# A change to a kernel

A Trainium2 kernel in raw Bass. Each change is traced through the code before it is run; then its result is given, and at the end why.

## The inputs

From the reference program:

~~~python
kernel_name = 'mk_vit_tower_cls_d1_tok_img1024_r4_9d7a92'
~~~

The reference program's inputs, by name, type and shape:

~~~text
x: float32 [64, 96, 96, 3]
cls_tok: float32 [1, 1, 256]
L0_tok_W_proj: float32 [256, 768]
L0_tok_b_proj: float32 [256]
L0_tok_pos_emb: float32 [36, 256]
L0_attn_W_qkv: float32 [256, 768]
L0_attn_b_qkv: float32 [768]
L0_attn_W_out: float32 [256, 256]
L0_attn_b_out: float32 [256]
L0_ffn_w1: float32 [1024, 256]
L0_ffn_conv_w: float32 [1024, 1, 3]
L0_ffn_conv_b: float32 [1024]
L0_ffn_w2: float32 [256, 1024]
~~~

## The kernel

This version passes the check below. Parts that the changes do not touch are left out, as marked.

~~~python
from contextlib import ExitStack
import numpy as np
import concourse.bass as bass
from concourse import mybir
F32 = mybir.dt.float32
BF16 = mybir.dt.bfloat16
ALU = mybir.AluOpType
ACT = mybir.ActivationFunctionType
AX = mybir.AxisListType
IMAGES, SIDE, CHANNELS = 64, 96, 3
PATCH = 16
GRID = SIDE // PATCH
TOKENS = GRID * GRID + 1
E = 256
HEADS = 16
DH = E // HEADS
HIDDEN = 1024
PATCH_DIM = PATCH * PATCH * CHANNELS
STRIP = PATCH * CHANNELS
LN_EPS = 1e-5
QUANT_EPS = 1e-5
QUANT_MAX = 127.0
ATTN_SCALE = E ** -0.5
ROUND = 12582912.0
P = 128
GI = 16
GROUPS = IMAGES // GI
GT = GI * TOKENS
HALF = GT // 2
HI = GI // 2
TILES = -(-GT // P)
ROWS = [min(P, GT - t * P) for t in range(TILES)]
BAND = GI * GRID
PC = PATCH_DIM // P
EC = E // P
HC = HIDDEN // P
PAIRS = GI // 2
SPAN = 64 + TOKENS
HH = HEADS // 2
TRI = 3
TK = TRI * TOKENS
NTRI = -(-HEADS // TRI)
DV = DH + 1
PITCH = TOKENS + 1
BANK = 512
XFILLS = 2 * PC
QFILLS = 8
C_ID, C_ONE = 0, P
# ... lines 49 to 54 left out
def constants():
    c = np.zeros((P, C_ALL), np.float32)
    c[:, C_ID:C_ID + P] = np.eye(P)
    c[:, C_ONE:C_ONE + P] = 1.0
    for h in range(HEADS):
# ... lines 60 to 66 stand in the diff
    av_filled=PAIRS, rec=PAIRS, o_ready=PAIRS, ot_filled=PAIRS, ot_evac=PAIRS,
    op_filled=TILES, h1=TILES, stats2=TILES, mv2=TILES, var2=1, rstd2=1, xn2=TILES, am2=TILES,
    clip1=1, inv1=1, sc1=1, q1s=TILES, q1=TILES, q1t_filled=TILES, q1t_evac=TILES, dg1=TILES, rb_filled=TILES,
    rbc=1, g_filled=HC, hs=HC, acc0=HC, acc1=HC, acc2=HC, u=HC, mag=HC, amax=HC, amt_filled=1, am3=2, clip2=1, inv2=1,
    sc2=1, dg2=TILES, sb_filled=TILES, us=HC, q2=HC, y_filled=HC, out_ready=TILES, out_stored=16 * TILES,
)
CREDIT = dict(out_ready=1, out_stored=1)
def build(nc, x, cls_tok, w_proj, b_proj, pos, w_qkv, b_qkv, w_out, b_out, w1, conv_w, conv_b, w2, consts, out):
    ctx = ExitStack()
    with ctx:
        def sb(name, shape, dt=F32):
            return ctx.enter_context(nc.sbuf_tensor(name, shape, dt))
        def sem(name):
            return ctx.enter_context(nc.semaphore(name))
        cst = sb("cst", [P, C_ALL])
        ident, ones = cst[:, C_ID:C_ID + P], cst[:, C_ONE:C_ONE + P]
        identb = sb("identb", [P, P], BF16)
        wpT = sb("wpT", [P, PC, E])
        wqkv = sb("wqkv", [P, EC, 3 * E])
        wout = sb("wout", [P, EC, E])
        t1 = sb("t1", [P, EC, HIDDEN], BF16)
# ... lines 88 to 93 left out
        table = sb("table", [P, TILES, E])
        wstat = sb("wstat", [P, 12])
        xr = sb("xr", [BAND, GRID, PATCH_DIM])
        patT = sb("patT", [P, PC, GT])
        h0 = sb("h0", [P, TILES, E])
# ... lines 99 to 103 left out
        kT = sb("kT", [P, EC, GT])
        kb = sb("kb", [P, EC, GI, HH, TOKENS])
        v = sb("v", [P, TILES, E])
        vblk = sb("vblk", [TK, GI, HEADS, DV])
# ... lines 108 to 116 left out
        oT = xlnT
        h1 = sb("h1", [P, TILES, E])
        st2 = sb("st2", [P, TILES, 6])
        mv2 = sb("mv2", [P, TILES, 2])
        small2 = sb("small2", [P, 7, TILES])
        xn2 = sb("xn2", [P, TILES, E])
# ... lines 123 to 129 stand in the diff
        amax = sb("amax", [P, GT])
        small3 = sb("small3", [P, 4, TILES])
        q2 = sb("q2", [P, HC, GT], BF16)
        pt37 = xn2[0:TOKENS, 0:2, :]
        q2_flat = q2[:, :, :].rearrange("p c n -> p (c n)")
        wp_raw = q2_flat.bitcast(F32)[:, 0:2 * PATCH_DIM].rearrange("p (m k) -> p m k", m=2)
        w1_raw = region[:, 0:HC * E]
        w2_raw = region[:, HC * E:2 * HC * E]
        tern1 = q2_flat[:, 0:HC * E]
        tern2 = q2_flat[:, HC * E:2 * HC * E]
        ps = ctx.enter_context(nc.psum_tensor("ps", [P, 8 * BANK], F32))
        def bank(b, n=1):
            return ps[:, b * BANK:(b + n) * BANK]
        held = sem("held")
        vscr = nc.dram_tensor("vscr", [GT, E], F32).ap()
        tscr = nc.dram_tensor("tscr", [GT, E], F32).ap()
        S = {name: sem(name) for name in PER_GROUP}
# ... lines 147 to 212 stand in the diff
        @block.sync
        def _(sp):
# ... lines 215 to 241 stand in the diff
                sp.dma_start(vscr[0:full].rearrange("(t p) e -> p t e", p=P), v[:, 0:TILES - 1, :])\
                    .then_inc(S["v_stored"], 16)
                sp.dma_start(vscr[full:GT], v[0:ROWS[-1], TILES - 1, :]).then_inc(S["v_stored"], 16)
                if not first:
                    sp.wait_ge(S["av_filled"], upto("av_filled", g, 0))
                    sp.sem_inc(held, 1)
                sp.wait_ge(S["v_stored"], upto("v_stored", g))
                for h in range(HEADS):
                    sp.dma_start(vblk[slot(h) * TOKENS:(slot(h) + 1) * TOKENS, :, h, 0:DH],
                                 vscr[:, h * DH:(h + 1) * DH].rearrange("(b k) d -> k b d", k=TOKENS))\
                        .then_inc(S["vblk"], 16)
            def outputs(g):
                for t in range(TILES):
# ... lines 255 to 268 stand in the diff
            sp.wait_ge(S["out_stored"], upto("out_stored", GROUPS - 1))
        @block.gpsimd
        def _(pool):
            for dst in (mv1[:, :, :], mv2[:, :, :], small2[:, :, :], small3[:, :, :]):
# ... lines 273 to 286 stand in the diff
                pool.tensor_scalar(small1[:, 0, :], mv1[:, :, 1], LN_EPS, 0.0, ALU.add, ALU.add).then_inc(S["var1"], 1)
# ... lines 288 to 294 stand in the diff
            def rstd2(g, _):
                pool.wait_ge(S["mv2"], upto("mv2", g))
                pool.sem_inc(held, 1)
                pool.tensor_scalar(small2[:, 0, :], mv2[:, :, 1], LN_EPS, 0.0, ALU.add, ALU.add).then_inc(S["var2"], 1)
# ... lines 299 to 306 stand in the diff
            act.dma_start(pt37[0:1, 0, :], cls_tok.rearrange("a b e -> (a b) e")).then_inc(ld_tab, 16)
            act.dma_start(pt37[1:TOKENS, 0, :], pos).then_inc(ld_tab, 16)
            act.dma_start(pt37[1:TOKENS, 1, :],
                          b_proj.rearrange("(a e) -> a e", a=1).to_broadcast([TOKENS - 1, E])).then_inc(ld_tab, 16)
            act.dma_start(bqk[:, :], b_qkv[0:2 * E].rearrange("(m p) -> p m", p=P),
                          allow_slow_non_contiguous=True).then_inc(ld_small, 16)
            act.dma_start(bv[:, :], b_qkv[2 * E:3 * E].rearrange("(a e) -> a e", a=1).to_broadcast([P, E]))\
                .then_inc(ld_small, 16)
# ... lines 315 to 336 stand in the diff
                act.activation(dst[:, 3 * w:3 * w + 3],
                               bank(4 + f % 2)[:, 0:3 * BAND].rearrange("p (w b h) -> p w b h", w=3, b=GI),
                               ACT.Copy).then_inc(S["xt_evac"], 1)
            def turn1(g, t):
# ... lines 341 to 378 left out
                    turn_quant(g, t)
            def turn_quant(g, t):
# ... lines 381 to 399 stand in the diff
                    act.wait_ge(S["amax"], upto("amax", g, c - 2))
                act.activation(acc[:, c % 3].rearrange("p (b n) -> p b n", b=GI), taps(c, 1), ACT.Identity,
                               bias=cb[:, c:c + 1], scale=cw[:, c, 1:2]).then_inc(S["acc0"], 1)
            def conv(g, c):
                act.wait_ge(S["acc2"], upto("acc2", g, c + 1))
# ... lines 405 to 417 stand in the diff
                n = src.shape[0]
                idt = ident if src.dtype == F32 else identb
                return pe.transpose(dst, src, idt[0:n, 0:n])
            pe.wait_ge(ld_cst, 16)
            pe.wait_ge(ld_wp, 16)
            for k in range(3):
                for a in range(2):
                    for m in range(EC):
                        c = 2 * k + a
                        ins = transpose(bank(k)[:, a * E + m * P:a * E + (m + 1) * P],
# ... lines 428 to 436 stand in the diff
                    ins = transpose(bank(4 + f % 2)[:, k * BAND:(k + 1) * BAND],
                                    xr[:, 3 * w + k, c * P:(c + 1) * P])
                ins.then_inc(S["xt_filled"], 1)
            def patch(g, t):
                if t == 0:
                    pe.wait_ge(wpt_ready, 3)
                    pe.wait_ge(S["xt_evac"], upto("xt_evac", g))
                if t >= 2:
                    pe.wait_ge(S["h0_added"], upto("h0_added", g, t - 1))
                r = ROWS[t]
                for c in range(PC):
                    ins = pe.matmul(bank(6 + t % 2)[0:r, 0:E], patT[:, c, t * P:t * P + r], wpT[:, c, :],
                                    start=(c == 0), stop=(c == PC - 1))
                ins.then_inc(S["patch_filled"], 1)
            def turn1(g, t):
# ... lines 452 to 455 left out
                for m in range(EC):
                    ins = transpose(bank(4 + t % 2)[:, m * P:m * P + r], xn1[0:r, t, m * P:(m + 1) * P])
                ins.then_inc(S["xnt_filled"], 1)
# ... lines 459 to 465 stand in the diff
                for k in range(EC):
                    ins = pe.matmul(bank(4 + i % 2)[:, 0:HALF], wqkv[:, k, m * P:(m + 1) * P],
                                    xlnT[:, k, n * HALF:(n + 1) * HALF], start=(k == 0), stop=(k == EC - 1))
                ins.then_inc(S["qk_filled"], 1)
            def vals(g, t):
# ... lines 471 to 475 left out
                for k in range(EC):
                    ins = pe.matmul(bank(6 + t % 2)[0:r, 0:E], xlnT[:, k, t * P:t * P + r], wqkv[:, k, 2 * E:3 * E],
                                    start=(k == 0), stop=(k == EC - 1))
                ins.then_inc(S["v_filled"], 1)
            def sbank(p):
# ... lines 481 to 487 stand in the diff
                if p == 1:
                    pe.wait_ge(S["out_ready"], upto("out_ready", g, 0))
                if p >= 2:
                    pe.wait_ge(S["sub"], upto("sub", g, p - 1))
                for m in range(EC):
                    for i in range(2):
                        img = 2 * p + i
                        w = 64 if i == 0 else TOKENS
                        ins = pe.matmul(bank(sbank(p) + m)[64 * i:64 * i + w, 0:HALF],
                                        qT[:, m, img * TOKENS:img * TOKENS + w],
                                        kb[:, m, img].rearrange("p h k -> p (h k)"), start=True, stop=True)
# ... lines 499 to 504 stand in the diff
                for j in range(NTRI):
                    a = triple_start(j) * TOKENS
                    ins = transpose(bank(4 + j // 3)[0:TK, (j % 3) * SPAN:(j % 3 + 1) * SPAN], flat[0:SPAN, a:a + TK])
                ins.then_inc(S["pt_filled"], 1)
            def values(g, p):
# ... lines 510 to 516 left out
                for j in range(NTRI):
                    h, n = TRI * j, min(TRI, HEADS - TRI * j)
                    for i in range(2):
                        w = 64 if i == 0 else TOKENS
                        ins = pe.matmul(bank(6)[64 * i:64 * i + w, h * DV:(h + n) * DV],
# ... lines 522 to 524 left out
                ins.then_inc(S["av_filled"], 1)
            def turn_out(g, p):
# ... lines 527 to 544 stand in the diff
                r = ROWS[t]
# ... lines 546 to 571 stand in the diff
                pe.wait_ge(S["amax"], upto("amax", g))
                for t in range(TILES):
                    ins = transpose(bank(0, 2)[0:ROWS[t], t * P:(t + 1) * P], amax[:, t * P:t * P + ROWS[t]])
                ins.then_inc(S["amt_filled"], 1)
            def row_scale2(g, t):
                row_scale(g, t, 2, "dg2", "sb_filled")
            def down(g, c):
                pe.wait_ge(S["q2"], upto("q2", g, c + 1))
                for t in range(TILES):
                    r = ROWS[t]
# ... lines 582 to 590 stand in the diff
                    for c in range(HC):
                        ins = transpose(bank(1 + m).bitcast(BF16)[:, c * P:(c + 1) * P],
# ... lines 593 to 626 stand in the diff
                    .then_inc(S["h0_added"], 1)
                dve.wait_ge(S["h0_added"], upto("h0_added", g, t + 1))
                dve.bn_stats(st1[0:r, t, :], h0[0:r, t, :]).then_inc(S["stats1"], 1)
                dve.wait_ge(S["stats1"], upto("stats1", g, t + 1))
                dve.sem_inc(held, 1)
                dve.bn_aggr(mv1[0:r, t, :], st1[0:r, t, :]).then_inc(S["mv1"], 1)
            def norm1(g, t):
                r = ROWS[t]
                if t == 0:
                    dve.wait_ge(S["rstd1"], upto("rstd1", g))
                dve.tensor_scalar(xn1[0:r, t, :], h0[0:r, t, :], mv1[0:r, t, 0:1], small1[0:r, 1, t:t + 1],
                                  ALU.subtract, ALU.mult).then_inc(S["xn1"], 1)
# ... lines 639 to 671 left out
            def project(g, t):
                r = ROWS[t]
                dve.wait_ge(S["op_filled"], upto("op_filled", g, t + 1))
# ... lines 675 to 681 stand in the diff
                dve.wait_ge(S["stats2"], upto("stats2", g, t + 1))
                dve.sem_inc(held, 1)
                dve.bn_aggr(mv2[0:r, t, :], st2[0:r, t, :]).then_inc(S["mv2"], 1)
            def norm2(g, t):
                r = ROWS[t]
                if t == 0:
# ... lines 688 to 693 stand in the diff
            def quant_scales(g, sm, top, a, names, wcol):
                clip, inv, sc = names
                dve.tensor_scalar(sm[:, a + 1, :], top, QUANT_EPS, None, ALU.max).then_inc(S[clip], 1)
                dve.wait_ge(S[clip], upto(clip, g))
                dve.reciprocal(sm[:, a + 4, :], sm[:, a + 1, :]).then_inc(S[inv], 1)
                dve.tensor_scalar(sm[:, a + 3, :], sm[:, a + 1, :], 1.0 / QUANT_MAX, wstat[:, wcol:wcol + 1],
                                  ALU.mult, ALU.mult)
                dve.wait_ge(S[inv], upto(inv, g))
                dve.tensor_scalar(sm[:, a + 2, :], sm[:, a + 4, :], QUANT_MAX, None, ALU.mult).then_inc(S[sc], 1)
# ... lines 703 to 708 stand in the diff
                if t >= 2:
                    dve.wait_ge(S["q1t_filled"], upto("q1t_filled", g, t - 1))
                dve.tensor_scalar(q1[0:r, t % 2, :], xn2[0:r, t, :], ROUND, None, ALU.subtract)\
                    .then_inc(S["q1"], 1)
            def hidden(g, c):
                if c == 0:
                    dve.wait_ge(S["rbc"], upto("rbc", g))
# ... lines 716 to 722 stand in the diff
                    .then_inc(S["hs"], 1)
            def conv(g, c):
                a = acc[:, c % 3].rearrange("p (b n) -> p b n", b=GI)
# ... lines 726 to 737 left out
            def scale2(g, _):
# ... lines 739 to 752 left out
                dve.tensor_scalar(small3[:, 2, :], small3[:, 2, :], QUANT_MAX, None, ALU.mult)\
                    .then_inc(S["sc2"], 1)
            def quant2(g, c):
# ... lines 756 to 797 stand in the diff
                for half in range(2):
# ... lines 799 to 807 stand in the diff
    import concourse.bacc as _bacc
    from concourse.bass_utils import run_bass_kernel_spmd as _run
# ... lines 810 to 812 left out
    for name, a in given:
        arrays[f"in_{name}_dram"] = a
        args.append(nc.dram_tensor(f"in_{name}_dram", a.shape, mybir.dt.from_np(a.dtype), kind="ExternalInput").ap())
    args.append(nc.dram_tensor("out_0_dram", (IMAGES, TOKENS, E), F32, kind="ExternalOutput").ap())
# ... lines 817 to 819 left out
~~~

## The check

Each version is built for the chip and then run in the instruction-level simulator with its race detector on. The run must end, and the outputs must be finite and agree with the reference within bounds. A version can fail by a data race, a semaphore race, a deadlock, NaN or inf, wrong values, a read of memory that it has not written, or a refusal by the build. The simulator fills memory that was never written with NaN and refuses most reads of bytes that still belong to an earlier tile.

## Change 1, to the kernel above

~~~diff
--- before.py
+++ after.py
@@ -60,7 +60,7 @@
         c[slot(h) * TOKENS:(slot(h) + 1) * TOKENS, C_SUM + h] = 1.0
     return c
 PER_GROUP = dict(
-    x_loaded=16 * GRID, xt_filled=XFILLS, xt_evac=XFILLS, patch_filled=TILES, h0_added=TILES,
+    x_left=8 * GRID, x_right=8 * GRID, xt_filled=XFILLS, xt_evac=XFILLS, patch_filled=TILES, h0_added=TILES,
     stats1=TILES, mv1=TILES, var1=1, rstd1=1, xn1=TILES, h0b=TILES, xnt_filled=TILES, xnt_evac=TILES,
     qk_filled=QFILLS, qk_evac=QFILLS, kb0=16 * HEADS, kb1=16 * HEADS, v_filled=TILES, v_ready=TILES, v_stored=32, vblk=16 * HEADS,
     s_filled=PAIRS, mx=PAIRS, sub=PAIRS, probs=PAIRS, pt_filled=PAIRS, pt_evac=PAIRS,
@@ -123,7 +123,7 @@
         xn1 = xn2
         q1 = sb("q1", [P, 2, E], BF16)
         q1T = sb("q1T", [P, EC, GT], BF16)
-        diag = sb("diag", [P, 2, P])
+        diag = sb("diag", [P, TILES, P])
         rbc = sb("rbc", [P, GT])
         hs = sb("hs", [P, 2, GI * PITCH + 2])
         acc = sb("acc", [P, 3, GT])
@@ -147,66 +147,83 @@
         def upto(name, g, n=None):
             k = PER_GROUP[name]
             return g * k + (k if n is None else n) + CREDIT.get(name, 0)
-        ld_cst, ld_wp, ld_w, ld_small, ld_tab, ld_w12 = (sem(n) for n in (
-            "ld_cst", "ld_wp", "ld_w", "ld_small", "ld_tab", "ld_w12"))
+        ld_cst, ld_wp, ld_w, ld_small, ld_tab, ld_w1, ld_w2 = (sem(n) for n in (
+            "ld_cst", "ld_wp", "ld_w", "ld_small", "ld_tab", "ld_w1", "ld_w2"))
         tab_sum, tab_stored, tab_loaded, tab_zero = (sem(n) for n in ("tab_sum", "tab_stored", "tab_loaded", "tab_zero"))
-        cleared, wpt_filled, wpt_ready = sem("cleared"), sem("wpt_filled"), sem("wpt_ready")
-        w_abs, w_tot, w_step, tern, ternT_filled, ternT_ready = (sem(n) for n in (
-            "w_abs", "w_tot", "w_step", "tern", "ternT_filled", "ternT_ready"))
+        cleared, kb_cleared, wpt_filled, wpt_ready = (sem(n) for n in (
+            "cleared", "kb_cleared", "wpt_filled", "wpt_ready"))
+        w_abs, w_tot, w_mean, w_inv, w1_step, w2_step, tern, ternT_filled, ternT_ready = (sem(n) for n in (
+            "w_abs", "w_tot", "w_mean", "w_inv", "w1_step", "w2_step", "tern", "ternT_filled", "ternT_ready"))
         identb_ready, vones, bv_scaled = sem("identb_ready"), sem("vones"), sem("bv_scaled")
         x_v = x.rearrange("(g b) (hp i) (wp j) c -> g wp (b hp) i (j c)", b=GI, i=PATCH, j=PATCH)
         out_v = out.rearrange("(g b) n e -> g (b n) e", b=GI)
-        MID = []
-        for s in range(PAIRS + 3):
-            MID += [(k, s - d) for k, d in (("scores", 0), ("turn_probs", 1), ("values", 2), ("turn_out", 3))
-                    if 0 <= s - d < PAIRS]
-        MID += [("project", t) for t in range(TILES)]
+        def pairs_of(t):
+            return -(-(t * P + ROWS[t]) // (2 * TOKENS))
+        def mid_order(with_front):
+            order = []
+            for s in range(PAIRS + 4):
+                order += [("project", t) for t in range(TILES) if pairs_of(t) + 3 == s]
+                order += [(k, s - d) for k, d in (("scores", 0), ("turn_probs", 1), ("values", 2), ("turn_out", 3))
+                          if 0 <= s - d < PAIRS]
+                if s == 0:
+                    order += [("qk_late", 6), ("qk_late", 7)] + [("residual", t) for t in range(TILES)]
+                if with_front and s >= PAIRS + 1:
+                    f = 4 * (s - PAIRS - 1)
+                    order += [("pixels", i) for i in range(f, f + 4)]
+            return order
         def back_order(with_front):
-            first = [("pixels", i) for i in range(XFILLS)] + [("patch", 0), ("patch", 1)]
-            front = {0: [("patch", 2)], 1: [("patch", 3)], 2: [("patch", 4), ("rstd1", 0)],
-                     3: [("norm1", t) for t in range(TILES)], 4: [("turn1", t) for t in range(TILES)],
-                     5: [("qk", 0), ("qk", 1)], 6: [("qk", 2), ("qk", 3)], 7: [("qk", 4), ("qk", 5)],
-                     8: [("qk", 6), ("qk", 7)]}
-            order = [("rstd2", 0)] + (first if with_front else [])
-            order += [("norm2", t) for t in range(TILES)] + [("scale1", 0)]
-            order += [("quant1", t) for t in range(TILES)] + [("row_scale1", t) for t in range(TILES)] + [("rbc", 0)]
+            order = [("load_silu", 0), ("rstd2", 0)] + [("norm2", t) for t in range(TILES)] + [("scale1", 0)]
+            order += [("diag1", t) for t in range(TILES)]
+            order += [("patch", 0), ("patch", 1)]
+            order += [("row_scale1", t) for t in range(TILES)]
+            order += [("embed", 0), ("quant1", 0), ("quant1", 1), ("embed", 1), ("quant1", 2), ("quant1", 3),
+                      ("rbc", 0), ("patch", 2), ("quant1", 4), ("expand", 0), ("expand", 1), ("patch", 3)]
+            front = {0: [("embed", 2), ("patch", 4)], 1: [("embed", 3)], 2: [("embed", 4), ("rstd1", 0)],
+                     3: [("norm1", t) for t in range(TILES)] + [("turn1", 0), ("turn1", 1)],
+                     4: [("turn1", 2), ("turn1", 3), ("turn1", 4)],
+                     5: [("qk", 0), ("qk", 1)], 6: [("qk", 2), ("qk", 3), ("vals", 0)],
+                     7: [("vals", 1), ("vals", 2)], 8: [("vals", 3), ("vals", 4)]}
             for c in range(HC + 2):
+                if 2 <= c + 1 < HC:
+                    order.append(("expand", c + 1))
                 if c < HC:
                     order.append(("hidden", c))
                 if 0 <= c - 1 < HC:
                     order.append(("conv", c - 1))
                 if 0 <= c - 2 < HC:
                     order.append(("absmax", c - 2))
-                if with_front:
-                    order += front.get(c, [])
+                order += front.get(c, [])
             order += [("turn_max", 0), ("scale2", 0)]
-            if with_front:
-                order += [("vals", t) for t in range(3)]
-            order += [("row_scale2", t) for t in range(TILES)]
-            if with_front:
-                order += [("vals", t) for t in range(3, TILES)]
+            order += [("diag2", t) for t in range(TILES)] + [("row_scale2", t) for t in range(TILES)]
+            order += [("qk", 4), ("qk", 5)]
             order += [("quant2", c) for c in range(HC)] + [("down", c) for c in range(HC)]
             order += [("result", t) for t in range(TILES)]
-            return order
-        FRONT0 = [("pixels", i) for i in range(XFILLS)] + [("patch", t) for t in range(TILES)] + [("rstd1", 0)]\
-            + [("norm1", t) for t in range(TILES)] + [("turn1", t) for t in range(TILES)]\
-            + [("qk", i) for i in range(QFILLS)]\
-            + [("vals", t) for t in range(TILES)]
-        FRONT_STEPS = {"pixels", "patch", "rstd1", "norm1", "turn1", "qk", "vals"}
+            return order if with_front else [(k, i) for k, i in order if k not in FRONT_STEPS]
+        FRONT_STEPS = {"pixels", "patch", "embed", "rstd1", "norm1", "turn1", "qk", "vals"}
+        FRONT0 = [("pixels", i) for i in range(XFILLS)] + [("patch", 0), ("patch", 1), ("embed", 0), ("patch", 2),
+                  ("embed", 1), ("patch", 3), ("embed", 2), ("w_sum", 0), ("patch", 4), ("embed", 3), ("w_sum", 1),
+                  ("embed", 4), ("rstd1", 0), ("w_scale", 0)]\
+            + [("norm1", t) for t in range(TILES)] + [("ternary", 0)] + [("turn1", t) for t in range(TILES)]\
+            + [("qk", i) for i in range(4)] + [("vals", t) for t in range(TILES)] + [("qk", 4), ("qk", 5)]\
+            + [("turn_weights", 0)]
         def run(engine, steps):
             def play(order, g):
                 for name, i in order:
                     if name in steps:
                         steps[name](g + 1 if name in FRONT_STEPS else g, i)
             play(FRONT0, -1)
-            if "setup_end" in steps:
-                steps["setup_end"]()
             with engine.Fori(0, GROUPS - 1) as g:
-                play(MID + back_order(True), g)
-            play(MID + back_order(False), GROUPS - 1)
+                play(mid_order(True) + back_order(True), g)
+            play(mid_order(False) + back_order(False), GROUPS - 1)
         QK = [(n, m) for m0 in (2, 0) for n in range(2) for m in (m0, m0 + 1)]
         def taps(c, k):
             return hs[:, c % 2, k:k + GI * PITCH].rearrange("p (b n) -> p b n", b=GI)[:, :, 0:TOKENS]
+        def hidden_bank(c):
+            return 2 * ((c + 1) % 2)
+        def project_at(t):
+            if t < 2:
+                return bank(7)[:, 0:E]
+            return bank([2, 3, 0][t - 2])[:, 0:E]
         def down_at(t):
             return bank([0, 1, 6][t // 2])[:, (t % 2) * E:(t % 2 + 1) * E]
         block = ctx.enter_context(nc.Block())
@@ -215,27 +232,34 @@
             def load_x(g):
                 for wp in range(GRID):
                     sp.dma_start(xr[:, wp, :].rearrange("p (i k) -> p i k", i=PATCH), x_v[g, wp])\
-                        .then_inc(S["x_loaded"], 16)
+                        .then_inc(S["x_left" if wp < GRID // 2 else "x_right"], 16)
             sp.dma_start(wp_raw, w_proj.rearrange("(m p) k -> p m k", p=P)).then_inc(ld_wp, 16)
             load_x(0)
+            sp.wait_ge(tab_sum, 1)
+            sp.dma_start(tscr.rearrange("(b n) e -> n b e", n=TOKENS),
+                         pt37[:, 0:1, :].to_broadcast([TOKENS, GI, E])).then_inc(tab_stored, 16)
+            sp.wait_ge(tab_stored, 16)
+            full = (TILES - 1) * P
+            sp.dma_start(table[:, 0:TILES - 1, :], tscr[0:full].rearrange("(t p) e -> p t e", p=P))\
+                .then_inc(tab_loaded, 16)
+            sp.dma_start(table[0:ROWS[-1], TILES - 1, :], tscr[full:GT]).then_inc(tab_loaded, 16)
+            sp.dma_start(w1_raw.rearrange("p (c k) -> p c k", c=HC), w1.rearrange("(c p) k -> p c k", p=P))\
+                .then_inc(ld_w1, 16)
             sp.dma_start(wqkv[:, :, :], w_qkv.rearrange("(m p) n -> p m n", p=P)).then_inc(ld_w, 16)
             sp.dma_start(wout[:, :, :], w_out.rearrange("(m p) n -> p m n", p=P)).then_inc(ld_w, 16)
-            sp.dma_start(w1_raw.rearrange("p (c k) -> p c k", c=HC), w1.rearrange("(c p) k -> p c k", p=P))\
-                .then_inc(ld_w12, 16)
             sp.dma_start(w2_raw.rearrange("p (m k) -> p m k", m=EC), w2.rearrange("(m p) k -> p m k", p=P))\
-                .then_inc(ld_w12, 16)
-            def keys(g, first):
-                if not first:
+                .then_inc(ld_w2, 16)
+            def keys(g, n, first):
+                if n == 0 and not first:
                     sp.wait_ge(S["s_filled"], upto("s_filled", g, 0))
                     sp.sem_inc(held, 1)
-                for n in range(2):
-                    sp.wait_ge(S["qk_evac"], upto("qk_evac", g, 2 * n + 2))
-                    for m in range(EC):
-                        for h in range(HH):
-                            rows = slice(h * DH, (h + 1) * DH)
-                            sp.dma_start(kb[rows, m, n * HI:(n + 1) * HI, h, :],
-                                         kT[rows, m, n * HALF:(n + 1) * HALF].rearrange("p (b k) -> p b k", b=HI))\
-                                .then_inc(S[f"kb{n}"], 16)
+                sp.wait_ge(S["qk_evac"], upto("qk_evac", g, 2 * n + 2))
+                for m in range(EC):
+                    for h in range(HH):
+                        rows = slice(h * DH, (h + 1) * DH)
+                        sp.dma_start(kb[rows, m, n * HI:(n + 1) * HI, h, :],
+                                     kT[rows, m, n * HALF:(n + 1) * HALF].rearrange("p (b k) -> p b k", b=HI))\
+                            .then_inc(S[f"kb{n}"], 16)
             def values(g, first):
                 sp.wait_ge(S["v_ready"], upto("v_ready", g))
                 full = (TILES - 1) * P
@@ -255,14 +279,16 @@
                     sp.wait_ge(S["out_ready"], upto("out_ready", g, t + 1))
                     sp.dma_start(out_v[g, t * P:t * P + ROWS[t]], h1[0:ROWS[t], t, :])\
                         .then_inc(S["out_stored"], 16)
-            sp.wait_ge(cleared, 9)
-            keys(0, True)
+            sp.wait_ge(kb_cleared, 2)
+            keys(0, 0, True)
             values(0, True)
+            keys(0, 1, True)
             with sp.Fori(0, GROUPS - 1) as g:
                 sp.wait_ge(S["xt_filled"], upto("xt_filled", g))
                 sp.sem_inc(held, 1)
                 load_x(g + 1)
-                keys(g + 1, False)
+                keys(g + 1, 0, False)
+                keys(g + 1, 1, False)
                 values(g + 1, False)
                 outputs(g)
             outputs(GROUPS - 1)
@@ -273,14 +299,24 @@
                 pool.memset(dst, 1.0).then_inc(cleared, 1)
             pool.memset(patT[:, :, :], 0.0).then_inc(cleared, 1)
             pool.memset(small1[:, 2, :], -0.5).then_inc(cleared, 1)
-            pool.memset(vblk[:, :, :, :], 0.0).then_inc(cleared, 1)
-            pool.memset(kb[:, :, :, :, :], 0.0).then_inc(cleared, 1)
             pool.memset(hs[:, :, :], 0.0).then_inc(cleared, 1)
+            pool.memset(vblk[:, :, :, :], 0.0).then_inc(kb_cleared, 1)
+            pool.memset(kb[:, :, :, :, :], 0.0).then_inc(kb_cleared, 1)
+            pool.wait_ge(cleared, 7)
             pool.wait_ge(ld_cst, 16)
-            pool.wait_ge(cleared, 9)
+            pool.wait_ge(kb_cleared, 2)
             pool.tensor_scalar(vblk[:, :, :, DH],
                                cst[0:TK, C_SUM:C_ALL].unsqueeze(1).to_broadcast([TK, GI, HEADS]),
                                1.0, 0.0, ALU.mult, ALU.add).then_inc(vones, 1)
+            def ternary(g, _):
+                pool.wait_ge(w_inv, 1)
+                pool.wait_ge(ld_w2, 16)
+                pool.tensor_scalar(w2_raw, w2_raw, wstat[:, 7:8], ROUND, ALU.mult, ALU.add).then_inc(w2_step, 1)
+                pool.wait_ge(w2_step, 1)
+                pool.tensor_scalar(w2_raw, w2_raw, ROUND, 1.0, ALU.subtract, ALU.min).then_inc(w2_step, 1)
+                pool.wait_ge(w2_step, 2)
+                pool.wait_ge(wpt_filled, 3)
+                pool.tensor_scalar(tern2, w2_raw, -1.0, 0.0, ALU.max, ALU.add).then_inc(tern, 1)
             def rstd1(g, _):
                 pool.wait_ge(S["mv1"], upto("mv1", g))
                 pool.sem_inc(held, 1)
@@ -288,7 +324,7 @@
                 pool.wait_ge(S["var1"], upto("var1", g))
                 pool.tensor_tensor(small1[:, 1, :], small1[:, 0, :], small1[:, 2, :], ALU.pow)\
                     .then_inc(S["rstd1"], 1)
-            def norm1(g, t):
+            def residual(g, t):
                 r = ROWS[t]
                 pool.wait_ge(S["xn1"], upto("xn1", g, t + 1))
                 pool.tensor_tensor(h0[0:r, t, :], h0[0:r, t, :], bo[0:r, :], ALU.add).then_inc(S["h0b"], 1)
@@ -299,8 +335,13 @@
                 pool.wait_ge(S["var2"], upto("var2", g))
                 pool.tensor_tensor(small2[:, 1, :], small2[:, 0, :], small1[:, 2, :], ALU.pow)\
                     .then_inc(S["rstd2"], 1)
+            def round2(g, c):
+                pool.wait_ge(S["us"], upto("us", g, c + 1))
+                pool.sem_inc(held, 1)
+                pool.tensor_scalar(q2[:, c], u[:, c], ROUND, ROUND, ALU.add, ALU.subtract).then_inc(S["q2"], 1)
             pool.wait_ge(ld_small, 16 * 6)
-            run(pool, dict(rstd1=rstd1, norm1=norm1, rstd2=rstd2))
+            run(pool, dict(rstd1=rstd1, residual=residual, rstd2=rstd2, quant2=round2,
+                           ternary=ternary))
         @block.scalar
         def _(act):
             act.dma_start(cst[:, :], consts).then_inc(ld_cst, 16)
@@ -315,22 +356,14 @@
             act.dma_start(bo[:, :], b_out.rearrange("(a e) -> a e", a=1).to_broadcast([P, E])).then_inc(ld_small, 16)
             act.dma_start(cw[:, :, :], conv_w.rearrange("(c p) a k -> p c (a k)", p=P)).then_inc(ld_small, 16)
             act.dma_start(cb[:, :], conv_b.rearrange("(c p) -> p c", p=P), allow_slow_non_contiguous=True).then_inc(ld_small, 32)
-            act.wait_ge(tab_sum, 1)
-            act.dma_start(tscr.rearrange("(b n) e -> n b e", n=TOKENS),
-                          pt37[:, 0:1, :].to_broadcast([TOKENS, GI, E])).then_inc(tab_stored, 16)
-            act.wait_ge(tab_stored, 16)
-            full = (TILES - 1) * P
-            act.dma_start(table[:, 0:TILES - 1, :], tscr[0:full].rearrange("(t p) e -> p t e", p=P))\
-                .then_inc(tab_loaded, 16)
-            act.dma_start(table[0:ROWS[-1], TILES - 1, :], tscr[full:GT]).then_inc(tab_loaded, 16)
             for k in range(3):
                 act.wait_ge(wpt_filled, k + 1)
                 act.activation(wpT[:, 2 * k:2 * k + 2, :], bank(k).rearrange("p (c e) -> p c e", c=2), ACT.Copy)\
                     .then_inc(wpt_ready, 1)
             act.wait_ge(ld_small, 16 * 6)
-            act.wait_ge(cleared, 9)
+            act.wait_ge(cleared, 7)
             def pixels(g, f):
-                c, w = divmod(f, 2)
+                w, c = divmod(f, PC)
                 act.wait_ge(S["xt_filled"], upto("xt_filled", g, f + 1))
                 dst = patT[:, c, :].rearrange("p (b n) -> p b n", b=GI)[:, :, 1:TOKENS]\
                     .rearrange("p b (h w) -> p w b h", w=GRID)
@@ -381,19 +414,11 @@
                 r = ROWS[t]
                 act.wait_ge(S["q1t_filled"], upto("q1t_filled", g, t + 1))
                 act.activation(q1T[:, :, t * P:t * P + r],
-                               bank(6 + t % 2)[:, 0:P].bitcast(BF16).rearrange("p (m q) -> p m q", m=2)[:, :, 0:r],
+                               bank(2 + t % 2)[:, 0:P].bitcast(BF16).rearrange("p (m q) -> p m q", m=2)[:, :, 0:r],
                                ACT.Copy).then_inc(S["q1t_evac"], 1)
-            def row_scale(g, t, filled, scale, done):
-                r = ROWS[t]
-                if t >= 2:
-                    act.wait_ge(S[filled], upto(filled, g, t - 1))
-                act.activation(diag[0:r, t % 2, 0:r], ident[0:r, 0:r], ACT.Copy, scale=scale[0:r, t:t + 1])\
-                    .then_inc(S[done], 1)
-            def row_scale1(g, t):
-                row_scale(g, t, "rb_filled", small2[:, 5, :], "dg1")
             def rbc_copy(g, _):
                 act.wait_ge(S["rb_filled"], upto("rb_filled", g))
-                act.activation(rbc[:, :], bank(4, 2)[:, 0:GT], ACT.Copy).then_inc(S["rbc"], 1)
+                act.activation(rbc[:, :], bank(0, 2)[:, 0:GT], ACT.Copy).then_inc(S["rbc"], 1)
             def hidden(g, c):
                 act.wait_ge(S["hs"], upto("hs", g, c + 1))
                 if c >= 3:
@@ -405,13 +430,11 @@
                 act.activation(u[:, c], acc[:, c % 3], ACT.Silu).then_inc(S["u"], 1)
                 act.wait_ge(S["u"], upto("u", g, c + 1))
                 act.activation(acc[:, c % 3], u[:, c], ACT.Abs).then_inc(S["mag"], 1)
-            def row_scale2(g, t):
-                if t == 0:
-                    act.wait_ge(S["sc2"], upto("sc2", g))
-                row_scale(g, t, "sb_filled", small3[:, 2, :], "dg2")
-            run(act, dict(pixels=pixels, turn1=turn1, qk=qk, scores=scores, turn_probs=turn_probs,
-                          turn_out=turn_out, quant1=quant1, row_scale1=row_scale1, rbc=rbc_copy, hidden=hidden,
-                          conv=conv, row_scale2=row_scale2))
+            def load_silu(g, _):
+                act.activation(wstat[:, 8:9], ident[:, 0:1], ACT.Silu)
+            run(act, dict(pixels=pixels, turn1=turn1, qk=qk, qk_late=qk, scores=scores, turn_probs=turn_probs,
+                          turn_out=turn_out, load_silu=load_silu, quant1=quant1, rbc=rbc_copy, hidden=hidden,
+                          conv=conv))
         @block.tensor
         def _(pe):
             def transpose(dst, src):
@@ -428,9 +451,12 @@
                                         wp_raw[:, m, c * P:(c + 1) * P])
                 ins.then_inc(wpt_filled, 1)
             def pixels(g, f):
-                c, w = divmod(f, 2)
-                if f == 0:
-                    pe.wait_ge(S["x_loaded"], upto("x_loaded", g))
+                w, c = divmod(f, PC)
+                if c == 0:
+                    half = "x_right" if w else "x_left"
+                    pe.wait_ge(S[half], upto(half, g))
+                if f < 2 and not (isinstance(g, int) and g == 0):
+                    pe.wait_ge(S["pt_evac"], upto("pt_evac", g, 0))
                 if f >= 2:
                     pe.wait_ge(S["xt_evac"], upto("xt_evac", g, f - 1))
                 for k in range(3):
@@ -459,7 +485,8 @@
             def qk(g, i):
                 n, m = QK[i]
                 if i == 0:
-                    pe.wait_ge(ld_w, 32)
+                    if isinstance(g, int) and g == 0:
+                        pe.wait_ge(ld_w, 32)
                     pe.wait_ge(S["xnt_evac"], upto("xnt_evac", g))
                 if i >= 2:
                     pe.wait_ge(S["qk_evac"], upto("qk_evac", g, i - 1))
@@ -481,7 +508,7 @@
                 return 2 * ((p + 1) % 2)
             def scores(g, p):
                 if p == 0:
-                    pe.wait_ge(S["qk_evac"], upto("qk_evac", g))
+                    pe.wait_ge(S["qk_evac"], upto("qk_evac", g, 6))
                 if p % (PAIRS // 2) == 0:
                     half = f"kb{2 * p // PAIRS}"
                     pe.wait_ge(S[half], upto(half, g))
@@ -499,6 +526,8 @@
                 ins.then_inc(S["s_filled"], 1)
             def turn_probs(g, p):
                 pe.wait_ge(S["probs"], upto("probs", g, p + 1))
+                if p == 0:
+                    pe.wait_ge(S["qk_evac"], upto("qk_evac", g))
                 if p >= 1:
                     pe.wait_ge(S["pt_evac"], upto("pt_evac", g, p))
                 flat = probs[:, p % 3].rearrange("p h k -> p (h k)")
@@ -527,18 +556,19 @@
                 pe.wait_ge(S["o_ready"], upto("o_ready", g, p + 1))
                 if p >= 1:
                     pe.wait_ge(S["ot_evac"], upto("ot_evac", g, p))
+                for t in range(2):
+                    if p == pairs_of(t):
+                        pe.wait_ge(S["h1"], upto("h1", g, t + 1))
                 for m in range(EC):
                     ins = transpose(bank(7)[:, m * P:m * P + SPAN], o_tok[0:SPAN, p % 2, m * P:(m + 1) * P])
                 ins.then_inc(S["ot_filled"], 1)
             def project(g, t):
                 r = ROWS[t]
-                if t == 0:
-                    pe.wait_ge(S["ot_evac"], upto("ot_evac", g))
+                pe.wait_ge(S["ot_evac"], upto("ot_evac", g, pairs_of(t)))
+                if t == 2:
                     pe.wait_ge(S["sub"], upto("sub", g))
-                if t >= 4:
-                    pe.wait_ge(S["h1"], upto("h1", g, t - 3))
                 for k in range(EC):
-                    ins = pe.matmul(bank(t % 4)[0:r, 0:E], oT[:, k, t * P:t * P + r], wout[:, k, :],
+                    ins = pe.matmul(project_at(t)[0:r], oT[:, k, t * P:t * P + r], wout[:, k, :],
                                     start=(k == 0), stop=(k == EC - 1))
                 ins.then_inc(S["op_filled"], 1)
             def quant1(g, t):
@@ -546,26 +576,27 @@
                 pe.wait_ge(S["q1"], upto("q1", g, t + 1))
                 if t >= 2:
                     pe.wait_ge(S["q1t_evac"], upto("q1t_evac", g, t - 1))
-                view = bank(6 + t % 2)[:, 0:P].bitcast(BF16)
+                view = bank(2 + t % 2)[:, 0:P].bitcast(BF16)
                 for m in range(EC):
                     ins = transpose(view[:, m * P:m * P + r], q1[0:r, t % 2, m * P:(m + 1) * P])
                 ins.then_inc(S["q1t_filled"], 1)
             def row_scale(g, t, b, ready, filled):
                 r = ROWS[t]
                 pe.wait_ge(S[ready], upto(ready, g, t + 1))
-                pe.matmul(bank(b, 2)[:, t * P:t * P + r], ones[0:r, :], diag[0:r, t % 2, 0:r],
+                pe.matmul(bank(b, 2)[:, t * P:t * P + r], ones[0:r, :], diag[0:r, t, 0:r],
                           start=True, stop=True).then_inc(S[filled], 1)
             def row_scale1(g, t):
-                row_scale(g, t, 4, "dg1", "rb_filled")
-            def hidden(g, c):
+                row_scale(g, t, 0, "dg1", "rb_filled")
+            def expand(g, c):
                 if c == 0:
                     pe.wait_ge(S["q1t_evac"], upto("q1t_evac", g))
-                    pe.wait_ge(S["h1"], upto("h1", g))
+                if c == 1:
+                    pe.wait_ge(S["rbc"], upto("rbc", g))
                 if c >= 2:
                     pe.wait_ge(S["hs"], upto("hs", g, c - 1))
                 for n in range(2):
                     for k in range(EC):
-                        ins = pe.matmul(bank(2 * (c % 2) + n)[:, 0:HALF], t1[:, k, c * P:(c + 1) * P],
+                        ins = pe.matmul(bank(hidden_bank(c) + n)[:, 0:HALF], t1[:, k, c * P:(c + 1) * P],
                                         q1T[:, k, n * HALF:(n + 1) * HALF], start=(k == 0), stop=(k == EC - 1))
                 ins.then_inc(S["g_filled"], 1)
             def turn_max(g, _):
@@ -582,9 +613,10 @@
                     ins = pe.matmul(down_at(t)[0:r], q2[:, c, t * P:t * P + r], t2[:, c, :],
                                     start=(c == 0 and t % 2 == 0), stop=(c == HC - 1), skip_group_check=True)
                 ins.then_inc(S["y_filled"], 1)
-            def setup_end():
+            def w_scale(g, _):
                 pe.wait_ge(w_abs, 2)
-                pe.matmul(bank(0)[:, 0:2], ones, wstat[:, 0:2], start=True, stop=True).then_inc(w_tot, 1)
+                pe.matmul(bank(3)[:, 0:2], ones, wstat[:, 0:2], start=True, stop=True).then_inc(w_tot, 1)
+            def turn_weights(g, _):
                 pe.wait_ge(tern, 2)
                 pe.wait_ge(identb_ready, 1)
                 for m in range(EC):
@@ -593,34 +625,32 @@
                                         tern1[:, c * E + m * P:c * E + (m + 1) * P])
                     ins.then_inc(ternT_filled, 1)
                 for half in range(2):
-                    if half == 1:
-                        pe.wait_ge(w_step, 3)
                     for c in range(HC // 2):
                         for m in range(EC):
                             ins = transpose(bank([3, 0][half]).bitcast(BF16)[:, (2 * c + m) * P:(2 * c + m + 1) * P],
                                             tern2[:, m * HIDDEN + (half * 4 + c) * P:m * HIDDEN + (half * 4 + c + 1) * P])
                     ins.then_inc(ternT_filled, 1)
                 pe.wait_ge(ternT_ready, 4)
-            run(pe, dict(pixels=pixels, patch=patch, qk=qk, vals=vals, scores=scores,
+            run(pe, dict(pixels=pixels, patch=patch, qk=qk, qk_late=qk, vals=vals, scores=scores,
                          turn_probs=turn_probs, values=values, turn_out=turn_out, project=project, quant1=quant1,
-                         turn1=turn1, row_scale1=row_scale1, hidden=hidden, turn_max=turn_max, row_scale2=row_scale2, down=down,
-                         setup_end=setup_end))
+                         turn1=turn1, row_scale1=row_scale1, expand=expand, turn_max=turn_max,
+                         row_scale2=row_scale2, down=down, w_scale=w_scale, turn_weights=turn_weights))
         @block.vector
         def _(dve):
             dve.memset(wstat[:, 2:3], 0.0).then_inc(S["out_ready"], 1)
             dve.memset(wstat[:, 3:4], 0.0).then_inc(S["out_stored"], 1)
-            dve.wait_ge(cleared, 9)
-            dve.wait_ge(ld_cst, 16)
-            dve.tensor_copy(identb[:, :], ident).then_inc(identb_ready, 1)
             dve.memset(pt37[0:1, 1, :], 0.0).then_inc(tab_zero, 1)
             dve.wait_ge(tab_zero, 1)
             dve.wait_ge(ld_tab, 48)
             dve.tensor_tensor(pt37[:, 0, :], pt37[:, 0, :], pt37[:, 1, :], ALU.add).then_inc(tab_sum, 1)
+            dve.wait_ge(ld_cst, 16)
+            dve.tensor_copy(identb[:, :], ident).then_inc(identb_ready, 1)
+            dve.wait_ge(cleared, 7)
             dve.wait_ge(ld_small, 16 * 6)
             dve.tensor_scalar(bv[:, :], bv[:, :], ATTN_SCALE, None, ALU.mult).then_inc(bv_scaled, 1)
-            def patch(g, t):
-                r = ROWS[t]
-                if t == 0:
+            def embed(g, t):
+                r = ROWS[t]
+                if isinstance(g, int) and g == 0 and t == 0:
                     dve.wait_ge(tab_loaded, 32)
                 dve.wait_ge(S["patch_filled"], upto("patch_filled", g, t + 1))
                 dve.tensor_tensor(h0[0:r, t, :], bank(6 + t % 2)[0:r, 0:E], table[0:r, t, :], ALU.add)\
@@ -675,7 +705,7 @@
                 dve.wait_ge(S["h0b"], upto("h0b", g, t + 1))
                 if t == 0:
                     dve.wait_ge(S["out_stored"], upto("out_stored", g, 0))
-                dve.tensor_tensor(h1[0:r, t, :], bank(t % 4)[0:r, 0:E], h0[0:r, t, :], ALU.add)\
+                dve.tensor_tensor(h1[0:r, t, :], project_at(t)[0:r], h0[0:r, t, :], ALU.add)\
                     .then_inc(S["h1"], 1)
                 dve.wait_ge(S["h1"], upto("h1", g, t + 1))
                 dve.bn_stats(st2[0:r, t, :], h1[0:r, t, :]).then_inc(S["stats2"], 1)
@@ -688,6 +718,12 @@
                     dve.wait_ge(S["rstd2"], upto("rstd2", g))
                 dve.tensor_scalar(xn2[0:r, t, :], h1[0:r, t, :], mv2[0:r, t, 0:1], small2[0:r, 1, t:t + 1],
                                   ALU.subtract, ALU.mult).then_inc(S["xn2"], 1)
+                if t >= 1:
+                    largest(g, t - 1)
+                if t == TILES - 1:
+                    largest(g, t)
+            def largest(g, t):
+                r = ROWS[t]
                 dve.wait_ge(S["xn2"], upto("xn2", g, t + 1))
                 dve.tensor_reduce(small2[0:r, 2, t:t + 1], xn2[0:r, t, :], AX.X, ALU.max,
                                   apply_absolute_value=True).then_inc(S["am2"], 1)
@@ -703,6 +739,18 @@
             def scale1(g, _):
                 dve.wait_ge(S["am2"], upto("am2", g))
                 quant_scales(g, small2, small2[:, 2, :], 2, ("clip1", "inv1", "sc1"), 4)
+            def diagonal(t, scale, done):
+                r = ROWS[t]
+                dve.tensor_scalar(diag[0:r, t, 0:r], ident[0:r, 0:r], scale[0:r, t:t + 1], None, ALU.mult)\
+                    .then_inc(S[done], 1)
+            def diag1(g, t):
+                if t == 0:
+                    dve.wait_ge(S["sc1"], upto("sc1", g))
+                diagonal(t, small2[:, 5, :], "dg1")
+            def diag2(g, t):
+                if t == 0:
+                    dve.wait_ge(S["sc2"], upto("sc2", g))
+                diagonal(t, small3[:, 2, :], "dg2")
             def quant1(g, t):
                 r = ROWS[t]
                 dve.wait_ge(S["q1s"], upto("q1s", g, t + 1))
@@ -716,7 +764,7 @@
                 dve.wait_ge(S["g_filled"], upto("g_filled", g, c + 1))
                 if c >= 2:
                     dve.wait_ge(S["acc2"], upto("acc2", g, c - 1))
-                src = bank(2 * (c % 2), 2).rearrange("p (n c) -> p n c", n=2)[:, :, 0:HALF]\
+                src = bank(hidden_bank(c), 2).rearrange("p (n c) -> p n c", n=2)[:, :, 0:HALF]\
                     .rearrange("p n (b k) -> p n b k", b=HI)
                 dst = taps(c, 1).rearrange("p (n b) k -> p n b k", n=2)
                 dve.tensor_tensor(dst, src, rbc[:, :].rearrange("p (n b k) -> p n b k", n=2, b=HI), ALU.mult)\
@@ -756,42 +804,31 @@
                 if c == 0:
                     dve.wait_ge(S["sb_filled"], upto("sb_filled", g))
                 dve.tensor_tensor(u[:, c], u[:, c], bank(2, 2)[:, 0:GT], ALU.mult).then_inc(S["us"], 1)
-                if c >= 1:
-                    round2(g, c - 1)
-                if c == HC - 1:
-                    round2(g, c)
-            def round2(g, c):
-                dve.wait_ge(S["us"], upto("us", g, c + 1))
-                dve.tensor_scalar(q2[:, c], u[:, c], ROUND, ROUND, ALU.add, ALU.subtract).then_inc(S["q2"], 1)
             def result(g, t):
                 r = ROWS[t]
                 if t == 0:
                     dve.wait_ge(S["y_filled"], upto("y_filled", g))
                 dve.scalar_tensor_tensor(out=h1[0:r, t, :], in0=down_at(t)[0:r], scalar=small3[0:r, 3, t:t + 1],
                                          in1=h1[0:r, t, :], op0=ALU.mult, op1=ALU.add).then_inc(S["out_ready"], 1)
-            def setup_end():
-                dve.wait_ge(ld_small, 16 * 6)
-                dve.wait_ge(ld_w12, 32)
-                for k, raw in enumerate((w1_raw, w2_raw)):
-                    dve.tensor_reduce(wstat[:, k:k + 1], raw, AX.X, ALU.add, apply_absolute_value=True)\
-                        .then_inc(w_abs, 1)
+            def w_sum(g, k):
+                dve.wait_ge((ld_w1, ld_w2)[k], 16)
+                dve.tensor_reduce(wstat[:, k:k + 1], (w1_raw, w2_raw)[k], AX.X, ALU.add,
+                                  apply_absolute_value=True).then_inc(w_abs, 1)
+            def w_scale(g, _):
                 dve.wait_ge(w_tot, 1)
-                dve.tensor_scalar(wstat[:, 4:6], bank(0)[:, 0:2], 1.0 / (HIDDEN * E), QUANT_EPS,
-                                  ALU.mult, ALU.max).then_inc(w_step, 1)
-                dve.wait_ge(w_step, 1)
-                dve.reciprocal(wstat[:, 6:8], wstat[:, 4:6]).then_inc(w_step, 1)
-                dve.wait_ge(w_step, 2)
-                n = 2
-                for k, (raw, t) in enumerate(((w1_raw, tern1), (w2_raw, tern2))):
-                    dve.tensor_scalar(raw, raw, wstat[:, 6 + k:7 + k], ROUND, ALU.mult, ALU.add)\
-                        .then_inc(w_step, 1)
-                    n += 1
-                    dve.wait_ge(w_step, n)
-                    dve.tensor_scalar(raw, raw, ROUND, 1.0, ALU.subtract, ALU.min).then_inc(w_step, 1)
-                    n += 1
-                    dve.wait_ge(w_step, n)
-                    dve.wait_ge(wpt_filled, 3)
-                    dve.tensor_scalar(t, raw, -1.0, None, ALU.max).then_inc(tern, 1)
+                dve.tensor_scalar(wstat[:, 4:6], bank(3)[:, 0:2], 1.0 / (HIDDEN * E), QUANT_EPS,
+                                  ALU.mult, ALU.max).then_inc(w_mean, 1)
+                dve.wait_ge(w_mean, 1)
+                dve.reciprocal(wstat[:, 6:8], wstat[:, 4:6]).then_inc(w_inv, 1)
+            def ternary(g, _):
+                dve.wait_ge(w_inv, 1)
+                dve.tensor_scalar(w1_raw, w1_raw, wstat[:, 6:7], ROUND, ALU.mult, ALU.add).then_inc(w1_step, 1)
+                dve.wait_ge(w1_step, 1)
+                dve.tensor_scalar(w1_raw, w1_raw, ROUND, 1.0, ALU.subtract, ALU.min).then_inc(w1_step, 1)
+                dve.wait_ge(w1_step, 2)
+                dve.wait_ge(wpt_filled, 3)
+                dve.tensor_scalar(tern1, w1_raw, -1.0, None, ALU.max).then_inc(tern, 1)
+            def turn_weights(g, _):
                 for m in range(EC):
                     dve.wait_ge(ternT_filled, m + 1)
                     dve.tensor_copy(t1[:, m, :], bank(1 + m).bitcast(BF16)).then_inc(ternT_ready, 1)
@@ -799,9 +836,10 @@
                     dve.wait_ge(ternT_filled, 3 + half)
                     dve.tensor_copy(t2[:, 4 * half:4 * half + 4, :].rearrange("p c e -> p (c e)"),
                                     bank([3, 0][half]).bitcast(BF16)).then_inc(ternT_ready, 1)
-            run(dve, dict(patch=patch, norm1=norm1, vals=vals, scores=scores, values=values, project=project,
-                          norm2=norm2, scale1=scale1, quant1=quant1, hidden=hidden, conv=conv, absmax=absmax,
-                          scale2=scale2, quant2=quant2, result=result, setup_end=setup_end))
+            run(dve, dict(embed=embed, norm1=norm1, vals=vals, scores=scores, values=values, project=project,
+                          norm2=norm2, scale1=scale1, diag1=diag1, quant1=quant1, hidden=hidden, conv=conv,
+                          absmax=absmax, scale2=scale2, diag2=diag2, quant2=quant2, result=result,
+                          w_sum=w_sum, w_scale=w_scale, ternary=ternary, turn_weights=turn_weights))
 _INS = ['x', 'cls_tok', 'L0_tok_W_proj', 'L0_tok_b_proj', 'L0_tok_pos_emb', 'L0_attn_W_qkv', 'L0_attn_b_qkv',
         'L0_attn_W_out', 'L0_attn_b_out', 'L0_ffn_w1', 'L0_ffn_conv_w', 'L0_ffn_conv_b', 'L0_ffn_w2']
 def kernel(**inputs):
~~~

### Trace

1. Hunks in order.
   - `PER_GROUP`: `x_loaded` becomes `x_left` and `x_right`.
   - `diag` grows from 2 to 5 slots.
   - Semaphores are split: `ld_w1`/`ld_w2`, `kb_cleared`, `w_mean`, `w_inv`, `w1_step`, `w2_step`.
   - `mid_order` is new, `back_order` and `FRONT0` are rewritten; `hidden_bank` and `project_at` choose banks.
   - SP: the table goes through `tscr` on this queue, and `keys` takes a half.
   - Pool: `cleared` 9 becomes 7; `ternary`, `residual` and `round2` are added.
   - ACT: `pixels` index swapped, `quant1` on banks 2-3, `rbc` from banks 0-1, `load_silu` added, the diagonals removed.
   - PE: waits in `pixels`, `qk`, `scores`, `turn_probs`, `turn_out`, `project`; `expand`, `w_scale`, `turn_weights` added.
   - DVE: start reordered, `embed`, `largest`, `diag1`/`diag2`, weight scaling split.

2. Constants: GT=592, HALF=296, TILES=5, rows 128,128,128,128,80, PAIRS=8, XFILLS=12. `x_left=8 * GRID` is 48, and three strips of 16 give 48. `cleared` counts four memsets in the loop, `patT`, `small1` and `hs`: 7. `kb_cleared` counts 2. `tern` is met only at 2, by one increment each from DVE and Pool. The counts agree.

3. Could `pixels` read a strip not loaded? `w, c = divmod(f, PC)`: f=0 waits for the left half and reads strips 0-2, f=6 waits for the right half and reads 3-5. In the loop the fills sit at s=9, 10, 11 as f=0-3, 4-7, 8-11, all twelve. SP loads the next x after `xt_filled` of the current group, which lies in the previous middle, so no cycle forms. Banks 4 and 5 last held `turn_probs`; `upto("pt_evac", g, 0)` with the advanced g is every evacuation of the current group.

4. Bank 7 holds `turn_out` and now projections 0 and 1. `pairs_of` gives 2,4,6,7,8, so projections fall at s=5,7,9,10,11. Projection 0 waits `ot_evac` 2, after which pairs 0 and 1 have left bank 7; `turn_out` 2 waits h1 1. Projection 1 waits `ot_evac` 4; `turn_out` 4 waits h1 2. Columns of oT: tile 0 needs 128, two pairs give 148; tile 3 needs 512, seven give 518. DVE meets project 0 before values 3, and the wait on `h0b` comes from `residual` at s=0. No cycle.

5. Projections 2, 3, 4 use banks 2, 3, 0. Do scores still sit there? `if t == 2: pe.wait_ge(S["sub"], upto("sub", g))` covers all eight pairs. The next writers are `row_scale1` in 0-1, which waits `dg1`, and `quant1` in 2-3, which waits `q1`; DVE issues both after reading every projection. The Trainium skill states that the VectorE queue is strict FIFO, and the chain of `h1`, `stats2` and `mv2` waits supplies completion as well.

6. Late queries: `scores` 0 waits only `qk_evac` 6. The first four fills are keys, 4 and 5 are queries of half 0, columns 0-295. Pair 3 reads at most 222:286 and 259:296. Pair 4 starts at column 296 and comes after `turn_probs` 0, which waits all eight. Fills 6 and 7 read `xlnT`, which is oT; the first `turn_out` is at s=3, later on PE, and ACT writes oT only after `ot_filled`. Closed.

7. Middle of the back: PE runs patch 0, 1, row scales, quant 0-3, patch 2, quant 4, expand 0, 1, patch 3, then patch 4. DVE runs diagonals, embed 0, quant 0, 1, embed 1, quant 2, 3, 4, hidden 0, embed 2. Patch 4 waits embed 2, behind hidden 0, which needs expand 0 and `rbc`; both precede it. ACT's `rbc` needs only the five row scales, already issued before PE's quant 0. Does any engine wait on a later item? None does in the printed lines; the start of ACT's `quant1` is left out.

8. Hidden banks: c=0 uses 2-3 after all `q1t_evac`, c=1 uses 0-1 after `rbc`, c=2 uses 2-3 after hs 1, c=7 uses 0-1 after hs 6. `hidden_bank` is used by both PE and DVE. `turn_max` in 0-1 waits all of `amax`, hence the last hidden read; `row_scale2` in 2-3 waits `dg2`, later still.

9. Diagonals: five slots, one per tile. `diag2` rewrites what `row_scale1` read; DVE's hidden 0 has waited `rbc`, which follows all `rb_filled`. The next `diag1` follows `quant2`'s wait on `sb_filled`. Scales: row 5 is written without an increment, but `sc1` is incremented by a later DVE instruction and `diag1` waits it.

10. Pool `round2` reads u after `us` and writes q2, both SBUF; the Trainium skill's ban on PSUM for this engine is respected, and `ternary` touches SBUF only. PE `down` waits `q2`. Reuse of q2 next group: DVE's `result` waited `y_filled` before any later `us`.

11. Setup: `w_scale` uses bank 3, first touched there; `turn_weights` rewrites it after `tern` 2, which follows `w_inv`. Banks 0-2 were freed by `wpt_ready` 3 in patch 0. `tern1` and `tern2` overlie `wp_raw`, and both writers wait `wpt_filled` 3. Pool does rstd1 before ternary, and DVE does w_scale before norm1, so no cycle. `w2_step` and `w1_step` each have one writer. The table: `tab_stored` is waited before its reload, and embed 0 waits `tab_loaded` 32, so pt37 is free before norm1 writes xn1.

12. SP: `keys` n=1 in the loop relies on the `s_filled` wait of n=0 just before. `values` waits `v_ready`, reached at c=8, before results; `outputs(g)` follows. PE waits `ld_w` only in group 0, at qk 0, ahead of vals. Can vals 4 collide with `down` in bank 6? DVE vals precede `quant2`, whose `us` gates `q2`.

13. `load_silu` writes `wstat[:, 8:9]`, a column with no printed reader. Repeats are on one engine, and ACT's own wait on `u` lies between them. Its input `ident` is ordered through `wpt_filled`, since PE waited `ld_cst`. `diag` grows by 1536 bytes; the total cannot be formed from the printed lines.

14. Forecast: no fault is found. The riskiest new access is projection 0 and 1 sharing bank 7 with `turn_out`, closed by `pe.wait_ge(S["h1"], upto("h1", g, t + 1))` and the `ot_evac` wait. What remains open is the unformed space total and the left-out lines, so a pass is expected.

Verdict before the run: it passes the check (chance of passing: 77 in 100).

### Result

The version passed the check.

## Why change 1 passed

A near version failed with a data race:

~~~text
PsumBankConflict: PSUM bank conflict (core 0): Activation READ(ps) and the earlier PE WRITE(ps) both use PSUM bank 7, partitions 0-31, and nothing orders them: the earlier instruction is PE instruction #257 and engine Activation is only synchronized with PE instructions through #255.
Prior Instruction I-1294 :  PE Matmult out=[dt.float32@ps_set+3840:[[4096, 128], [1, 256]]] in=[dt.float32@wout_set+256:[[512, 128], [1, 256]], dt.float32@xlnT_set+592:[[1184, 128], [1, 128]]] start_tensor_calc=False stop_tensor_calc=True tile_size=(128, 128) tile_position=(0, 0)  update:S[op_filled]++1
[cut]
~~~

From that version to this one:

~~~diff
--- before.py
+++ after.py
@@ -163,4 +163,5 @@
             order = []
             for s in range(PAIRS + 4):
+                order += [("project", t) for t in range(TILES) if pairs_of(t) + 3 == s]
                 order += [(k, s - d) for k, d in (("scores", 0), ("turn_probs", 1), ("values", 2), ("turn_out", 3))
                           if 0 <= s - d < PAIRS]
@@ -170,5 +171,4 @@
                     f = 4 * (s - PAIRS - 1)
                     order += [("pixels", i) for i in range(f, f + 4)]
-                order += [("project", t) for t in range(TILES) if pairs_of(t) + 3 == s]
             return order
         def back_order(with_front):
@@ -223,5 +223,5 @@
         def project_at(t):
             if t < 2:
-                return bank(7)[:, E:2 * E]
+                return bank(7)[:, 0:E]
             return bank([2, 3, 0][t - 2])[:, 0:E]
         def down_at(t):
@@ -557,4 +557,7 @@
                 if p >= 1:
                     pe.wait_ge(S["ot_evac"], upto("ot_evac", g, p))
+                for t in range(2):
+                    if p == pairs_of(t):
+                        pe.wait_ge(S["h1"], upto("h1", g, t + 1))
                 for m in range(EC):
                     ins = transpose(bank(7)[:, m * P:m * P + SPAN], o_tok[0:SPAN, p % 2, m * P:(m + 1) * P])
@@ -563,6 +566,4 @@
                 r = ROWS[t]
                 pe.wait_ge(S["ot_evac"], upto("ot_evac", g, pairs_of(t)))
-                if t == 1:
-                    pe.wait_ge(S["h1"], upto("h1", g, 1))
                 if t == 2:
                     pe.wait_ge(S["sub"], upto("sub", g))
~~~

Bank 7 is the place most easily broken: `turn_out` transposes into it, Activation evacuates it, and projections 0 and 1 now write it too.

`pairs_of` gives 2 and 4 for these tiles, so they run at s=5 and s=7. The new first hunk issues them before that step's `turn_out` 2 or 4. At that point `pe.wait_ge(S["ot_evac"], upto("ot_evac", g, pairs_of(t)))` covers every earlier evacuation of bank 7. The later transpose is held by `if p == pairs_of(t)` and its wait on `h1`, so VectorE has read the projection first.

The near version placed `project` after that step's `turn_out` and relied on separate columns, `bank(7)[:, E:2 * E]`. Its message names a write at ps+3840, which is 7*512+256, with `wout` offset 256 and `xlnT` offset 592: projection 0, k=1. The wait covered pairs 0 and 1 only. The Activation read is likely pair 2's evacuation, synchronized only through PE #255 while the write is #257.

The deciding rule is in the message and agrees with the Trainium skill's PSUM page: two engines on one bank and 32-partition quadrant must be ordered, disjoint columns included. How this version behaves on a chip is not run.

The trace in hindsight. Step 4 decided it: it put projections 0 and 1 at s=5 and 7, quoted the `ot_evac` counts 2 and 4, and closed the way back with the `h1` waits on `turn_out` 2 and 4. Step 14 named the same bank as the riskiest access, and the near version's message bears that out.

The result settles the space total left open in step 13. It also settles, for the simulator, the left-out start of Activation's `quant1` in step 7. Step 4 rested on the evacuation of `turn_out`, which is left out; the message at least shows Activation reading bank 7.

To carry over. When a matmul output moves into a PSUM bank that another engine evacuates, check at its place in the issue order that its wait covers the evacuation of every fill issued before it, or that this evacuation itself waits for the output, and that the next writer waits for its reader or its reader waits for that writer. Separate columns of the bank do not replace those waits.
